# Gated cross-attention followed by a quantised feed-forward block over eight batches

A Trainium2 kernel in raw Bass, and a series of changes to it. Each change is traced through the code, then its result is given.

The kernel holds the residual `X` for eight batches in SBUF, adds the attention output to it, and then runs a feed-forward block whose operands are scaled and rounded to integers. GELU results go to a ring of three slots; five groups are spilled to DRAM and reloaded into a slot as its earlier contents are consumed. The second product visits the batches as positions 0 to 7: positions below `PLAIN` use ordinary matmuls from `hq`, and later ones use seven half-size products built from sums of blocks. The scalar engine scales the numbers, the vector engine forms sums and adds products and bias into `X`, the tensor engine multiplies, and sync reloads and stores. Order between engines comes from explicit semaphores, several of which GpSimd or the vector engine raises at the start.

## The inputs

The reference program's inputs, by name, type and shape:

~~~text
x: float32 [8, 512, 512]
ctx_1024: float32 [8, 512, 512]
g_xattn: float32 [1]
g_ffn: float32 [1]
L0_xattn_wqg: float32 [512]
L0_xattn_bqg: float32 [512]
L0_xattn_wkg: float32 [512]
L0_xattn_bkg: float32 [512]
L0_xattn_wvg: float32 [512]
L0_xattn_bvg: float32 [512]
L0_xattn_wql: float32 [512]
L0_xattn_bql: float32 [512]
L0_xattn_wkl: float32 [512]
L0_xattn_bkl: float32 [512]
L0_xattn_wvl: float32 [512]
L0_xattn_bvl: float32 [512]
L0_xattn_wp: float32 [512]
L0_xattn_bp: float32 [512]
L0_ffn_w1: float32 [2048, 512]
L0_ffn_b1: float32 [2048]
L0_ffn_w2: float32 [512, 2048]
L0_ffn_b2: float32 [512]
~~~

## The kernel

This version passes the check below. Parts that the changes do not touch are left out, as marked.

~~~python
from contextlib import ExitStack
import concourse.bass as bass
from concourse import mybir
P = 128
F32 = mybir.dt.float32
BF16 = mybir.dt.bfloat16
F16 = mybir.dt.float16
I16 = mybir.dt.int16
ALU = mybir.AluOpType
ACT = mybir.ActivationFunctionType
AX = mybir.AxisListType
EPS = 1e-5
QP = 127.0
MIN_RANGE = 1e-6
MAGIC = 12582912.0
def gated_xattn_ffn(nc, x, ctx, ctxT, gates, cols, turned, b2, rows, blocks, w1T, w2T, out):
    B, N, D = x.shape
    HID = w1T.shape[1]
    NH = D // P
    NT = N // P
    KH = HID // P
    T = B * NT
    SCALE = float(D) ** -0.5
    PIECES = 8
    PW = NH * HID // PIECES
    SLOTS = 3
    CH = 4
    CW = KH // CH * N
    SPILLED = B - SLOTS
    MAXIMA = B * CH - 2 + 2 * KH // CH
    PAIR = 2 * P + 1
    PLAIN = 2
    HK = KH // 2
    HN = N // 2
    assert (B, N, D, HID) == (8, 512, 512, 2048)
    x_v = x.rearrange("b (p i) d -> b p i d", i=NT)
    ctx_v = ctx.rearrange("b (p i) d -> b p i d", i=NT)
    out_v = out.rearrange("b (p i) d -> b p i d", i=NT)
    w1_v = w1T.rearrange("(k p) (a n) -> p k a n", p=P, a=PIECES // NH)
    w2_v = w2T.rearrange("(q k p) n -> q p k n", p=P, q=PIECES)
    spill = nc.dram_tensor("spilled_hidden", (SPILLED * CH, P, CW), F32, kind="Internal").ap()
    with ExitStack() as es:
        def sb(name, shape, dt):
            return es.enter_context(nc.sbuf_tensor(name, shape, dt))
        def sem(name):
            return es.enter_context(nc.semaphore(name))
        X = sb("X", [P, B, NT, D], F32)
        w1q = sb("w1q", [P, NH * HID], BF16)
        w2q = sb("w2q", [P, KH * D], F16)
        ring = sb("ring", [P, SLOTS * CH, CW], F32)
        mid = sb("mid", [P, 3072], F32)
        ident = sb("ident", [P, P], F32)
        small = sb("small", [P, 528], F32)
        taken = [0]
        def part(n):
            taken[0] += n
            assert taken[0] <= 528
            return small[:, taken[0] - n:taken[0]]
# ... lines 59 to 76 left out
        def cut(n):
            place[0] += n
            assert place[0] <= 2 * CH * CW
            return flat[:, place[0] - n:place[0]]
# ... lines 81 to 83 left out
        RUNS = NT * NH // 2 - 1
# ... lines 85 to 115 left out
        WQ, BQ, WV, BV = \
            [[colv[:, (4 * g + c) * NH:(4 * g + c + 1) * NH] for g in range(2)] for c in range(4)]
        WP = colv[:, 8 * NH:9 * NH]
        B1 = colv[:, 9 * NH:9 * NH + KH]
        PS = es.enter_context(nc.psum_tensor("PS", [P, 8, 512], F32))
# ... lines 121 to 127 left out
        OUT_BANK = [0, 1, 6, 7]
        def spread(bank):
            return PS[:, bank, 0:P]
        H_BANK = [0, 1, 2, 3, 6, 7]
        def hidden_bank(s, h):
            return H_BANK[(KH * s + h) % len(H_BANK)]
        assert KH * SLOTS % len(H_BANK) == 0
        psX = PS[:, 4:6, :].bitcast(BF16).rearrange("p a (k n) -> p (a k) n", n=N)
        cols_in, gates_in, rows_in, blocks_in, b2_in = (sem(n) for n in
            ("cols_in", "gates_in", "rows_in", "blocks_in", "b2_in"))
        spread_done, scaled = sem("spread_done"), sem("scaled")
        x_in = [sem(f"x_in{b}") for b in range(B)]
        k_in = [sem(f"k_in{s}") for s in range(2)]
        cT_in = [sem(f"cT_in{s}") for s in range(2)]
        first_in = sem("first_in")
        w1_in = [sem(f"w1_in{k}") for k in range(NH)]
        w2_in = [sem(f"w2_in{n}") for n in range(2)]
        zeroed = sem("zeroed")
        ident_ready = sem("ident_ready")
        ones_ready = sem("ones_ready")
        consts = sem("consts")
        tanh_ready = sem("tanh_ready")
        setup = sem("setup")
        bn_done, aggr_done, ln_step, nmr_done = (sem(n) for n in ("bn_done", "aggr_done", "ln_step", "nmr_done"))
        q_done, ks_step, g_done, sk_done, rh_done = (sem(n) for n in
            ("q_done", "ks_step", "g_done", "sk_done", "rh_done"))
        yf_done, x0_done = sem("yf_done"), sem("x0_done")
        w1a_step = sem("w1a_step")
        kc_done, ya_done, w1v_done = sem("kc_done"), sem("ya_done"), sem("w1v_done")
        a_done, aT_done, L_done, r_done = (sem(n) for n in ("a_done", "aT_done", "L_done", "r_done"))
        gw_done, s_done, exp_done = (sem(n) for n in ("gw_done", "s_done", "exp_done"))
        rz_done, rw_done, en_done, t_done, tn_done, tl_done = (sem(n) for n in
            ("rz_done", "rw_done", "en_done", "t_done", "tn_done", "tl_done"))
        m_done, c_done, row_done = (sem(n) for n in ("m_done", "c_done", "row_done"))
        o_done, x2_done, nm_done, sq_done, mxd_done = (sem(n) for n in
            ("o_done", "x2_done", "nm_done", "sq_done", "mxd_done"))
        early_step = sem("early_step")
        first_rz, first_rw = sem("first_rz"), sem("first_rw")
        ve_done, last_ve, rstd_done = sem("ve_done"), sem("last_ve"), sem("rstd_done")
        w1_step, w1y_done, w1q_done = (sem(n) for n in ("w1_step", "w1y_done", "w1q_done"))
        w1_all, w2_all, x_all, h_all = (sem(n) for n in ("w1_all", "w2_all", "x_all", "h_all"))
        w2_step, w2y_done, w2q_done = (sem(n) for n in ("w2_step", "w2y_done", "w2q_done"))
        xs_step, xs_pow, scales = (sem(n) for n in ("xs_step", "xs_pow", "scales"))
        y_done, xq_done, xT_done, xqT_done = (sem(n) for n in ("y_done", "xq_done", "xT_done", "xqT_done"))
        h_done, gelu_done, hm_done = (sem(n) for n in ("h_done", "gelu_done", "hm_done"))
        spilled = [sem(f"spilled{s}") for s in range(SLOTS)]
        back_in = [[sem(f"back_in{s}_{c}") for c in range(CH)] for s in range(SLOTS)]
        hs_step, hscale = sem("hs_step"), sem("hscale")
        b2_done, xb_done, hy_done, hq_done = (sem(n) for n in ("b2_done", "xb_done", "hy_done", "hq_done"))
        hq_used = [sem(f"hq_used{c}") for c in range(CH - 1)]
        product_done = sem("product_done")
        hq_half = sem("hq_half")
        weight_sums, t1_done, multiplied, added = (sem(n) for n in ("weight_sums", "t1_done", "multiplied", "added"))
        a11_done, a12_done, a22_done, s1_done, s2_done, s3_done, s4_done = (sem(n) for n in
            ("a11_done", "a12_done", "a22_done", "s1_done", "s2_done", "s3_done", "s4_done"))
        out_done, stored = sem("out_done"), sem("stored")
        def keys(b, i, a, h):
            return k_sb[b % 2][:, i, a, h * (P + 1):h * (P + 1) + P]
        def key_tile(b, i):
            k = k_sb[b % 2][:, i]
            return bass.AP(tensor=k.tensor, offset=k.offset, ap=[k.ap[0], [PAIR, NH // 2], [P + 1, 2], [1, P]])
        def key_loads(b):
            return 48 * (b // 2) + 48
        def loads(b):
            return 16 * (b // 2) + 16
        def wait(eng, semaphore, n):
            if n > 0:
                eng.wait_ge(semaphore, n)
        def groups(eng, body):
            for g in range(B):
                body(g, g % SLOTS, g // SLOTS, g == B - 1)
        def positions(eng, body):
            for p in range(B):
                body(p, (p + SPILLED) % B, (p + SPILLED) % SLOTS, p // SLOTS, p % 2)
        def place_of(p):
            return (p + SPILLED) % B, (p + SPILLED) % SLOTS
        def numbers(p, rows, k):
            y = ring16[:, place_of(p)[1] * CH + 2 * k:place_of(p)[1] * CH + 2 * k + 2, 0:CW]
            return y.rearrange("p c (k n) -> p c k n", n=N)[:, :, :, HN * rows:HN * rows + HN]
        def own(p, c):
            return blocks_r[:, place_of(p)[1] * CH + c, CW:2 * CW].rearrange("p (k n) -> p k n", n=HN)
        def split(operand):
            return operand.rearrange("p (c k) n -> p c k n", c=2)
        def A11(p):
            return own(p, 0)
        def S1(p):
            return own(p, 1)
        def S2(p):
            return own(p, 2)
        def A12(p):
            return own(p, 3)
        def S4(p):
            return blocks_h[:, 0]
        def S3(p):
            return blocks_h[:, 1 + 2 * (p % 2)]
        def A22(p):
            return blocks_h[:, 2]
        LAST_BANK = (3, 4, 6)
        def bank_of(p, n):
            return LAST_BANK[n] if p == B - 1 else 3 * (p % 2) + n
        def sums_of(p, n):
            if (p, n) == (B - 1, 1):
                return PS[:, 4:6, 0:HN]
            return PS[:, bank_of(p, n), :].rearrange("p (j n) -> p j n", j=2)
        def quarter_of(p, rows, cols):
            return X[:, place_of(p)[0], 2 * rows:2 * rows + 2, HN * cols:HN * cols + HN]
        def order(p):
            first = [(p, 1), (p, 5)] + ([(p - 1, 4)] if p > PLAIN else []) + [(p, 6), (p, 2)]
            return first + ([(p, 3), (p, 7)] if p < B - 1 else [(p, 7), (p, 3), (p, 4)])
        TURN = {product: n + 1 for n, product in enumerate(m for p in range(PLAIN, B) for m in order(p))}
        def count(p):
            return p - PLAIN + 1
        block = es.enter_context(nc.Block())
        @block.sync
        def _(sp):
            def load_x(b):
                sp.dma_start(X[:, b, :, :], x_v[b]).then_inc(x_in[b], 16)
# ... lines 245 to 252 left out
            def load_cT(b):
                wait(sp, o_done, 4 * (b - 1))
                sp.dma_start(cT_sb[b % 2], ctxT[b]).then_inc(cT_in[b % 2], 16)
            def load_w1(k):
                sp.dma_start(w_stage.rearrange("p (k a n) -> p k a n", k=NH, n=PW)[:, k], w1_v[:, k]).then_inc(w1_in[k], 16)
            def load_w2(q):
                if q < PIECES - 1:
                    sp.wait_ge(w1q_done, q + 1)
                else:
                    sp.wait_ge(w1v_done, 1)
                sp.dma_start(w_stage[:, bass.ds(q * PW, PW)].rearrange("p (k n) -> p k n", n=D),
                             w2_v[q]).then_inc(w2_in[2 * q // PIECES], 16)
# ... lines 265 to 277 left out
            for b in range(2, B):
                if b + 1 < B:
                    load_k(b + 1)
                if b + 2 < B:
                    load_x(b + 2)
                load_cT(b)
                if b == 2:
                    load_w1(3)
            for q in range(PIECES):
                load_w2(q)
            for g in range(SPILLED):
                for c in range(CH):
                    sp.wait_ge(gelu_done, KH * g + (c + 1) * KH // CH + len(H_BANK))
                    sp.dma_start(spill[g * CH + c], ring[:, (g % SLOTS) * CH + c, :]).then_inc(spilled[g % SLOTS], 16)
            for p in range(B):
                g = (p - 1 + SPILLED) % B
                if p > PLAIN:
                    sp.wait_ge(added, TURN[p - 1, 4])
                    sp.dma_start(out_v[g], X[:, g, :, :]).then_inc(stored, 16)
                if p + SLOTS < B:
                    for c in range(CH):
                        if p < PLAIN:
                            sp.wait_ge(hq_done, KH * p + (c + 1) * KH // CH)
                        elif c == 0:
                            sp.wait_ge(s2_done, count(p))
                            sp.wait_ge(s3_done, count(p))
                            sp.wait_ge(multiplied, TURN[p, 1])
                        elif c == 1:
                            sp.wait_ge(multiplied, TURN[p, 5])
                        elif c == 2:
                            sp.wait_ge(a22_done, count(p))
                            sp.wait_ge(s4_done, count(p))
                            sp.wait_ge(multiplied, TURN[p, 6])
                        else:
                            sp.wait_ge(multiplied, TURN[p, 2])
                        if p == 0 and c == 0:
                            for n in range(SLOTS):
                                sp.wait_ge(spilled[n], 16 * CH * len(range(n, SPILLED, SLOTS)) + 1)
                        sp.dma_start(ring[:, place_of(p)[1] * CH + c, :],
                                     spill[place_of(p + SLOTS)[0] * CH + c]).then_inc(back_in[place_of(p)[1]][c], 16)
                if 1 <= p <= PLAIN:
                    sp.wait_ge(out_done, NT * (p + 2))
                    sp.dma_start(out_v[g], X[:, g, :, :]).then_inc(stored, 16)
            g = place_of(B - 1)[0]
            sp.wait_ge(added, TURN[B - 1, 7])
            sp.dma_start(out_v[g, :, 2:4, HN:D], X[:, g, 2:4, HN:D]).then_inc(stored, 16)
            sp.wait_ge(added, TURN[B - 1, 3])
            sp.dma_start(out_v[g, :, 0:2, :], X[:, g, 0:2, :]).then_inc(stored, 16)
            for j in range(2):
                sp.wait_ge(added, TURN[B - 1, 4] + j)
                sp.dma_start(out_v[g, :, 2 + j, 0:HN], X[:, g, 2 + j, 0:HN]).then_inc(stored, 16)
            sp.wait_ge(stored, 16 * (B - 1 + 4))
        @block.gpsimd
        def _(pool):
            for semaphore in [xqT_done, hm_done, product_done] + spilled + hq_used + [a for c in back_in for a in c]:
                pool.sem_inc(semaphore, 1)
            nc.gpsimd.memset(ident[:, :], 0.0).then_inc(zeroed, 1)
            nc.gpsimd.memset(half[:, :], -0.5).then_inc(consts, 1)
            nc.gpsimd.memset(sel, 0.0).then_inc(zeroed, 1)
            nc.gpsimd.memset(first_row, 0.0).then_inc(zeroed, 1)
# ... lines 338 to 365 left out
            def key_rows(b):
                pool.wait_ge(kc_done, b - 1)
                nc.gpsimd.tensor_tensor(Rh[0:64, :], Rh[0:64, :], rowc[0:64, :], ALU.mult).then_inc(rh_done, 1)
            def weighted(b):
                pool.wait_ge(rz_done, b + 1)
                nc.gpsimd.tensor_tensor(rw[:, :], rZ[:, :], wp2[:, :], ALU.mult).then_inc(rw_done, 1)
                pool.wait_ge(rw_done, b + 1)
                for j in range(2 * NH):
                    nc.gpsimd.tensor_scalar(E_sb[:, j, :], E_sb[:, j, :], rw[:, j:j + 1], 1.0,
                                            ALU.mult, ALU.mult).then_inc(en_done, 1)
# ... lines 376 to 386 left out
            def quantise_w1(q):
                pool.wait_ge(w1_step, 4 * NH + 4)
                w = w_stage[:, q * PW:q * PW + PW]
                nc.gpsimd.tensor_scalar(w, w, ISW1, MAGIC, ALU.mult, ALU.add).then_inc(w1y_done, 1)
                pool.wait_ge(w1y_done, q + 1)
                nc.gpsimd.tensor_scalar(w1q[:, q * PW:q * PW + PW], w, -MAGIC, 1.0, ALU.add, ALU.mult).then_inc(w1q_done, 1)
# ... lines 393 to 440 left out
        def _(act):
# ... lines 442 to 448 left out
            def squares(b, tiles):
# ... lines 450 to 452 left out
                if b < B - 2:
                    act.wait_ge(x2_done, 4 * b + 4)
                    nc.scalar.activation(nmean[:, 4 * b:4 * b + 4], sums[:, 4 * b:4 * b + 4], ACT.Copy,
                                         scale=-1.0 / D).then_inc(nm_done, 4)
                for i in tiles:
                    t = 4 * b + i
                    if b >= B - 2:
                        act.wait_ge(x2_done, t + 1)
                        nc.scalar.activation(nmean[:, t:t + 1], sums[:, t:t + 1], ACT.Copy,
                                             scale=-1.0 / D).then_inc(nm_done, 1)
                    act.wait_ge(nm_done, t + 1)
                    nc.scalar.activation(out[:, i, :], X[:, b, i, :], ACT.Square, bias=nmean[:, t:t + 1],
                                         accum_out=ssq[:, t:t + 1]).then_inc(sq_done, 1)
            def weights_out(b):
                act.wait_ge(t_done, b + 1)
                wait(act, c_done, b)
                for g in range(2):
                    nc.scalar.activation(Tn_sb[:, NH * g:NH * g + NH, :], psT[:, NH * g:NH * g + NH, :],
                                         ACT.Copy).then_inc(tn_done, 1)
            def key_copy(b):
                act.wait_ge(sk_done, b + 1)
                act.wait_ge(r_done, b)
                nc.scalar.activation(Rh[0:64, :], psK, ACT.Identity, scale=1.0, bias=acol[0:64, 64:65]).then_inc(kc_done, 1)
            def left_rows(b):
                act.wait_ge(aT_done, b + 1)
                wait(act, r_done, b)
                nc.scalar.activation(L_sb[0:64, :], psA, ACT.Copy).then_inc(L_done, 1)
            def local_out(b):
                wait(act, o_done, 4 * (b - 1))
                for h in range(NH):
                    nc.scalar.activation(M_sb[b % 2][:, h, :], psT[:, NH + h, :], ACT.Copy,
                                         scale=WV[1][:, h:h + 1]).then_inc(tl_done, 1)
            def normalise(b):
                act.wait_ge(nmr_done, b + 1)
                wait(act, g_done, b - 1)
                for i in range(NT if b > 1 else 2):
                    nc.scalar.activation(q_sb[b % 2][:, i].rearrange("p h d -> p (h d)"), X[:, b, i, :], ACT.Identity,
                                         scale=rstd1[:, i:i + 1], bias=nmr1[:, i:i + 1]).then_inc(q_done, 1)
            def exponentials(b):
                wait(act, t_done, b)
# ... lines 493 to 497 left out
            def quantise_last_w1():
                act.wait_ge(w1_step, 4 * NH + 4)
                w = w_stage[:, (PIECES - 1) * PW:PIECES * PW]
                nc.scalar.activation(w, w, ACT.Copy, scale=ISW1, bias=MAGIC).then_inc(w1a_step, 1)
                act.wait_ge(w1a_step, 1)
                nc.scalar.activation(w1q[:, (PIECES - 1) * PW:PIECES * PW], w, ACT.Copy, scale=1.0,
# ... lines 504 to 507 left out
            for g in range(2):
                for h in range(NH):
                    nc.scalar.activation(W2o[:, NH * g + h, :], PS[:, 2 + g, h * P:(h + 1) * P], ACT.Copy,
                                         scale=WQ[g][:, h:h + 1]).then_inc(scaled, 1)
            left_rows(0)
            normalise(1)
            exponentials(0)
            for g in range(2):
                nc.scalar.activation(bvb[:, NH * g:NH * g + NH, :],
                                     BV[g].rearrange("p (h r) -> p h r", r=1).to_broadcast([P, NH, P]),
                                     ACT.Copy).then_inc(scaled, 1)
            nc.scalar.activation(bpt, psC, ACT.Copy, scale=tg[:, 0:1]).then_inc(scaled, 1)
            for b in range(B):
                weights_out(b)
# ... lines 522 to 532 left out
                elif b == B - 1:
                    squares(b - 1, range(NT - 1, NT))
                    quantise_last_w1()
                    squares(b, range(NT))
                else:
                    squares(b, range(NT))
            nc.scalar.preload_act_table(ACT.Gelu)
# ... lines 540 to 542 left out
            for k in (1, 3):
                nc.scalar.activation(ring16[:, 3, k * N:(k + 1) * N], PS[:, 2 + k, :], ACT.Copy,
                                     scale=ISX).then_inc(ya_done, 1)
            act.wait_ge(scales, 1)
            def group(g, s, turn, last):
                act.wait_ge(spilled[s], 16 * CH * turn + 1)
                for h in range(KH):
                    c = h // (KH // CH)
                    if h == 0:
                        act.wait_ge(hm_done, turn * (CH * SLOTS) + 1)
                    if g == 1 and h == KH // 2:
                        act.wait_ge(xT_done, 3)
                    if g == 2 and h % (KH // CH) == 0:
                        act.wait_ge(w2q_done, c + 1)
                    act.wait_ge(h_done, KH * g + h + 1)
                    nc.scalar.activation(ring[:, s * CH + c, (h % CH) * N:(h % CH + 1) * N], PS[:, hidden_bank(s, h), :], ACT.Gelu,
                                         scale=SC1, bias=bias1[:, h:h + 1]).then_inc(gelu_done, 1)
            groups(act, group)
            act.wait_ge(h_done, KH * B)
            act.dma_start(b2t, b2.to_broadcast([P, D])).then_inc(b2_in, 16)
            act.wait_ge(hscale, 1)
            for k in range(2 * KH // CH):
                c, n = k // (KH // CH), k % (KH // CH)
                a = N // 2 if k == 0 else 0
                nc.scalar.activation(hq16[:, c, n, a:N], ring[:, (SPILLED % SLOTS) * CH + c, n * N + a:(n + 1) * N],
                                     ACT.Copy, scale=ISH).then_inc(hy_done, 1)
            def chunk(s, turn, c):
                act.wait_ge(back_in[s][c], 16 * turn + 1)
                nc.scalar.activation(ring16[:, s * CH + c, 0:CW], ring[:, s * CH + c, :], ACT.Copy,
                                     scale=ISH).then_inc(hy_done, KH // CH)
            def rows_of(p):
                for c in range(2 if p == 0 else 0, CH):
                    chunk(place_of(p)[1], p // SLOTS, c)
            def plain_a12(p):
                act.wait_ge(hy_done, KH * p + KH)
                nc.scalar.activation(split(A12(p)), numbers(p, 0, 1), ACT.Copy).then_inc(a12_done, 1)
            def plain_a22(p):
                if p == PLAIN:
                    act.wait_ge(hq_used[2], PLAIN + 1)
                else:
                    act.wait_ge(multiplied, TURN[p - 1, 4])
                nc.scalar.activation(split(A22(p)), numbers(p, 1, 1), ACT.Copy).then_inc(a22_done, 1)
            for p in range(PLAIN + 1):
                rows_of(p)
            plain_a12(PLAIN)
            for p in range(PLAIN + 1, B):
                rows_of(p)
                plain_a22(p - 1)
# ... lines 591 to 593 left out
        def _(dve):
            V = nc.vector
            dve.sem_inc(out_done, 2 * NT)
            def normalise(b):
                dve.wait_ge(nmr_done, b + 1)
                for i in (2, 3):
                    V.tensor_scalar(q_sb[b % 2][:, i].rearrange("p h d -> p (h d)"), X[:, b, i, :], rstd1[:, i:i + 1],
                                    nmr1[:, i:i + 1], ALU.mult, ALU.add).then_inc(q_done, 1)
            def tile_statistics(b, tiles):
                for i in tiles:
                    if i == 0:
                        dve.wait_ge(first_in if b == 0 else x_in[b], 16)
                        wait(dve, aggr_done, 4 * b)
                    if b == 0 and i == 2:
                        dve.wait_ge(x_in[0], 16)
                    V.bn_stats(st[:, i, :], X[:, b, i, :]).then_inc(bn_done, 1)
            def joined_statistics(b):
                wait(dve, nmr_done, b)
                for i in range(NT):
                    dve.wait_ge(bn_done, 4 * b + i + 1)
                    V.bn_aggr(mv[:, i, :], st[:, i, :]).then_inc(aggr_done, 1)
            def statistics(b):
                tile_statistics(b, range(NT))
                joined_statistics(b)
# ... lines 618 to 633 left out
            def key_rows(b):
                dve.wait_ge(sk_done, b + 1)
                wait(dve, r_done, b)
                V.scalar_tensor_tensor(Rh[0:64, :], psK, acol[0:64, 64:65], rowc[0:64, :], ALU.add,
                                       ALU.mult).then_inc(rh_done, 1)
            def scores(b):
                dve.wait_ge(r_done, b + 1)
                dve.wait_ge(gw_done, 2 * b + 2)
                for j in range(2 * NH):
                    V.tensor_tensor_reduce(S_sb[:, j, :], S_sb[:, j, :], psR[:, j, :], -SCALE, 3.0e38, ALU.add, ALU.min,
                                           nb[:, j:j + 1]).then_inc(s_done, 1)
            def largest_square(b):
                dve.wait_ge(sq_done, 4 * b + 4)
                V.tensor_reduce(mxd[:, 4 * b:4 * b + 4], sq_sb, AX.X, ALU.max).then_inc(mxd_done, 1)
# ... lines 648 to 654 left out
            def w1_max(pieces):
                for n in pieces:
                    dve.wait_ge(w1_in[n // 4], 16)
                    V.tensor_reduce(w1max[:, n:n + 1], w_stage[:, n * HID // 4:(n + 1) * HID // 4], AX.X, ALU.max,
                                    apply_absolute_value=True).then_inc(w1_step, 1)
# ... lines 660 to 666 left out
            def w2_max(k):
                dve.wait_ge(w2_in[k // 2], 16 * PIECES // 2)
                V.tensor_reduce(w2max4[:, k:k + 1], w_stage[:, k * CW:(k + 1) * CW], AX.X, ALU.max,
                                apply_absolute_value=True).then_inc(w2_step, 1)
            def reciprocals(b):
                dve.wait_ge(exp_done, 8 * b + 8)
                wait(dve, rw_done, b)
                V.reciprocal(rZ[:, :], Z[:, :]).then_inc(rz_done, 1)
            def weighted(b):
                dve.wait_ge(rz_done, b + 1)
                V.tensor_tensor(rw[:, :], rZ[:, :], wp2[:, :], ALU.mult).then_inc(rw_done, 1)
                dve.wait_ge(rw_done, b + 1)
                for j in range(2 * NH):
                    V.tensor_scalar(E_sb[:, j, :], E_sb[:, j, :], rw[:, j:j + 1], None, ALU.mult).then_inc(en_done, 1)
            def half_weighted(g):
                heads = slice(NH * g, NH * g + NH)
                dve.wait_ge(exp_done, NH * g + NH)
                V.reciprocal(rZ[:, heads], Z[:, heads]).then_inc(first_rz if g == 0 else rz_done, 1)
                dve.wait_ge(first_rz if g == 0 else rz_done, 1)
                V.tensor_tensor(rw[:, heads], rZ[:, heads], wp2[:, heads], ALU.mult).then_inc(first_rw if g == 0 else rw_done, 1)
                dve.wait_ge(first_rw if g == 0 else rw_done, 1)
                for j in range(NH * g, NH * g + NH):
                    V.tensor_scalar(E_sb[:, j, :], E_sb[:, j, :], rw[:, j:j + 1], None, ALU.mult).then_inc(en_done, 1)
            def constant_row(b):
                dve.wait_ge(scaled, 2 * NH + 3)
                dve.wait_ge(c_done, b + 1)
                wait(dve, o_done, 4 * b)
                V.tensor_tensor(c_sb, psC, bpt, ALU.add).then_inc(row_done, 1)
            def value_weights(b):
                dve.wait_ge(tn_done, 2 * b + 1)
                for h in range(NH):
                    dve.wait_ge(tl_done, NH * b + h + 1)
                    V.scalar_tensor_tensor(M_sb[b % 2][:, h, :], psT[:, h, :], WV[0][:, h:h + 1], M_sb[b % 2][:, h, :],
                                           ALU.mult, ALU.add).then_inc(m_done, 1)
            def add_product(b, tiles):
                for i in tiles:
                    dve.wait_ge(o_done, 4 * b + i + 1)
                    V.scalar_tensor_tensor(X[:, b, i, :], PS[:, OUT_BANK[i], :], 1.0, X[:, b, i, :], ALU.mult, ALU.add,
                                           accum_out=sums[:, 4 * b + i:4 * b + i + 1]).then_inc(x2_done, 1)
# ... lines 706 to 793 left out
            def x_scale():
                V.reciprocal(SX, ISX).then_inc(xs_step, 1)
                dve.wait_ge(xs_step, 6)
                V.tensor_tensor(SC1, SX, SW1, ALU.mult).then_inc(xs_step, 1)
                dve.wait_ge(xs_step, 7)
                V.tensor_scalar(bias1[:, :], B1, SC1, None, ALU.mult).then_inc(scales, 1)
            def quantise_first():
                yt = ring16[:, 3, 0:NH * N].rearrange("p (k n) -> p k n", k=NH)
                def shifted(k):
                    V.tensor_scalar(yt[:, k], PS[:, 2 + k, :], ISX, None, ALU.mult).then_inc(y_done, 2)
                def integers(k):
                    if k % 2 == 0:
                        dve.wait_ge(y_done, k + 2)
                    else:
                        dve.wait_ge(ya_done, (k + 1) // 2)
                    V.tensor_copy(xqT[:, 0, k], yt[:, k]).then_inc(x0_done, 1)
# ... lines 810 to 814 left out
                for k in range(1, NH):
                    integers(k)
            def quantise_x(g, s, turn):
                if isinstance(g, int) and g == 2:
                    s = 1
                    dve.wait_ge(xT_done, 2)
                    dve.wait_ge(xq_done, 4)
                else:
                    dve.wait_ge(spilled[s], 16 * CH * turn + 1)
                if isinstance(g, int) and g >= SLOTS:
                    dve.wait_ge(hm_done, CH * (g - SLOTS + 1) + 1)
                dve.wait_ge(xs_step, 8)
                yt = ring16[:, s * CH + 3, 0:NT * D].rearrange("p (i d) -> p i d", i=NT)
# ... lines 828 to 834 left out
            def evacuate(g, s):
                dve.wait_ge(xT_done, g + 1)
                for n in range(2):
                    V.tensor_copy(xqT[:, s, 2 * n:2 * n + 2], psX[:, 2 * n:2 * n + 2]).then_inc(xqT_done, 1)
# ... lines 839 to 866 left out
            V.reciprocal(ISW2, SW2).then_inc(w2_step, 1)
            def group(g, s, turn, last):
                if g > 1 and not last:
                    quantise_x(g + 1, (s + 1) % SLOTS, turn + (s + 1) // SLOTS)
# ... lines 871 to 885 left out
            dve.wait_ge(hs_step, 3)
            V.reciprocal(ISH, SH).then_inc(hscale, 1)
            def finish(p, g, par):
                dve.wait_ge(xb_done, 2 * p + 2)
                for i in range(NT):
                    dve.wait_ge(product_done, NT * p + i + 2)
                    xi = X[:, g, i, :]
                    V.scalar_tensor_tensor(xi, PS[:, par * NT + i, :], SC2, xi, ALU.mult, ALU.add).then_inc(out_done, 1)
            def chunk(p, s, c):
                dve.wait_ge(hy_done, KH * p + (c + 1) * KH // CH)
                if c < CH - 1:
                    dve.wait_ge(hq_used[c], p + 1)
                else:
                    dve.wait_ge(product_done, NT * p + 1)
                V.tensor_copy(hq[:, c].rearrange("p k n -> p (k n)"), ring16[:, s * CH + c, 0:CW]).then_inc(hq_done, KH // CH)
            dve.wait_ge(hscale, 1)
            V.tensor_scalar(hq16[:, 0, 0, 0:N // 2], ring[:, (SPILLED % SLOTS) * CH, 0:N // 2], ISH, None,
                            ALU.mult).then_inc(hq_half, 1)
            dve.wait_ge(hq_half, 1)
            V.tensor_copy(hq[:, 0, 0, 0:N // 2], hq16[:, 0, 0, 0:N // 2]).then_inc(hq_half, 1)
            V.scalar_tensor_tensor(SC2, SH, SW2, tg[:, 1:2], ALU.mult, ALU.mult).then_inc(hs_step, 1)
            for k in range(2 * KH // CH):
                c, n = k // (KH // CH), k % (KH // CH)
                a = N // 2 if k == 0 else 0
                dve.wait_ge(hy_done, k + 1)
                V.tensor_copy(hq[:, c, n, a:N], hq16[:, c, n, a:N]).then_inc(hq_done, 1)
            for c in range(2, CH - 1):
                chunk(0, SPILLED % SLOTS, c)
            dve.wait_ge(hs_step, 4)
            dve.wait_ge(b2_in, 16)
            V.tensor_scalar(b2t, b2t, SC2, None, ALU.mult).then_inc(b2_done, 1)
            def plain_a11(p):
                dve.wait_ge(hy_done, KH * p + KH // 2)
                V.tensor_copy(split(A11(p)), numbers(p, 0, 0)).then_inc(a11_done, 1)
            def first_sum(p):
                dve.wait_ge(hy_done, KH * p + KH)
                V.tensor_tensor(split(S1(p)), numbers(p, 1, 0), numbers(p, 1, 1), ALU.add).then_inc(s1_done, 1)
            def second_sum(p):
                dve.wait_ge(s1_done, count(p))
                V.tensor_tensor(split(S2(p)), split(S1(p)), numbers(p, 0, 0), ALU.subtract).then_inc(s2_done, 1)
            def third_sum(p):
                if p == PLAIN:
                    dve.wait_ge(hq_used[1], PLAIN + 1)
                elif p == PLAIN + 1:
                    dve.wait_ge(product_done, NT * PLAIN + 1)
                else:
                    dve.wait_ge(multiplied, TURN[p - 2, 7])
                V.tensor_tensor(split(S3(p)), numbers(p, 0, 0), numbers(p, 1, 0), ALU.subtract).then_inc(s3_done, 1)
            def fourth_sum(p):
                dve.wait_ge(s2_done, count(p))
                if p == PLAIN:
                    dve.wait_ge(hq_used[0], PLAIN + 1)
                else:
                    dve.wait_ge(multiplied, TURN[p - 1, 3])
                V.tensor_tensor(split(S4(p)), numbers(p, 0, 1), split(S2(p)), ALU.subtract).then_inc(s4_done, 1)
            def add_bias(p, half):
                xg = X[:, place_of(p)[0], 2 * half:2 * half + 2, :]
                V.tensor_tensor(xg, xg, b2t.rearrange("p (i d) -> p i d", i=1).to_broadcast([P, 2, D]),
                                ALU.add).then_inc(xb_done, 1)
            def add_quarter(p, product, bank, rows, cols):
                dve.wait_ge(multiplied, TURN[p, product])
                x = quarter_of(p, rows, cols)
                V.scalar_tensor_tensor(x, sums_of(p, bank), SC2, x, ALU.mult, ALU.add).then_inc(added, 1)
            def plain(p, g, s, par):
                n = p + 1
                chunk(p, s, CH - 1)
                add_bias(p, 0)
                add_bias(p, 1)
                if n < PLAIN:
                    for c in range(CH - 1):
                        chunk(n, (s + 1) % SLOTS, c)
                else:
                    plain_a11(n)
                    dve.wait_ge(weight_sums, 2)
                    V.tensor_tensor(T4, B21, T2, ALU.subtract).then_inc(weight_sums, 1)
                    dve.wait_ge(hq_used[1], PLAIN + 1)
                    V.tensor_tensor(T1, B12, B11, ALU.subtract).then_inc(t1_done, 1)
                    first_sum(n)
                    second_sum(n)
                    add_bias(n, 0)
                    add_bias(n, 1)
                finish(p, g, par)
            def position(p, g, s, turn, par):
                n = p + 1
                if p < PLAIN:
                    plain(p, g, s, par)
                    return
                fourth_sum(p)
                dve.wait_ge(xb_done, 2 * p + 2)
                add_quarter(p, 1, 1, 0, 0)
                third_sum(p)
                add_quarter(p, 5, 2, 1, 1)
                if n < B:
                    add_bias(n, 0)
                if p > PLAIN:
                    add_quarter(p - 1, 4, 1, 1, 0)
                if n < B:
                    plain_a11(n)
                add_quarter(p, 6, 1, 0, 1)
                if n < B:
                    first_sum(n)
                dve.wait_ge(added, TURN[p, 1])
                add_quarter(p, 2, 0, 0, 0)
                if n < B:
                    second_sum(n)
                    dve.wait_ge(added, TURN[p, 6])
                    add_quarter(p, 3, 2, 0, 1)
                    add_bias(n, 1)
                dve.wait_ge(added, TURN[p, 5])
                add_quarter(p, 7, 1, 1, 1)
                if n == B:
                    dve.wait_ge(added, TURN[p, 6])
                    add_quarter(p, 3, 2, 0, 1)
                    for j in range(2):
                        dve.wait_ge(multiplied, TURN[p, 4] + j)
                        x = X[:, g, 2 + j, 0:HN]
                        V.scalar_tensor_tensor(x, sums_of(p, 1)[:, j], SC2, x, ALU.mult, ALU.add).then_inc(added, 1)
            dve.wait_ge(b2_done, 1)
            positions(dve, position)
        @block.tensor
        def _(pe):
            def keep_warm(n, bank=2):
                for _ in range(n):
                    nc.tensor.matmul(PS[:, bank, 0:P], ident[:, :], ident[:, :], start=True, stop=True)
            def across(bank, column):
                return nc.tensor.transpose(spread(bank), column.to_broadcast([P, P]), ident[:, :])
            def gram(b):
                pe.wait_ge(k_in[b % 2], key_loads(b))
                pe.wait_ge(q_done, 4 * b + 4)
                for h in range(NH):
                    if h % 2 == 0:
                        wait(pe, x2_done, 4 * (b - 2) + h // 2 + 1)
                    for i in range(NT):
# ... lines 1019 to 1023 left out
            def key_sums(b):
                wait(pe, s_done, 8 * b)
                pe.wait_ge(ks_step, 3 * b + 3)
                nc.tensor.matmul(psK, sel, ksum.rearrange("p h e -> p (h e)"), start=True, stop=True).then_inc(sk_done, 1)
            def turn_columns(b):
                pe.wait_ge(a_done, b + 1)
                nc.tensor.transpose(psA, acol[:, 0:64], ident[:, :]).then_inc(aT_done, 1)
# ... lines 1031 to 1141 left out
            pe.wait_ge(w1v_done, 1)
            def group(g, s, turn, last):
                for h in range(KH):
                    if g == 1 and h == 1:
# ... lines 1146 to 1173 left out
            def plain(p, par):
                pe.wait_ge(out_done, NT * (p + 1))
                for c in range(CH):
                    pairs = [(k, i) for k in range(KH // CH) for i in range(NT)]
                    if c == CH - 1:
                        pairs = [(k, i) for i in range(NT) for k in range(KH // CH)]
                    for k, i in pairs:
                        kk = c * (KH // CH) + k
                        if p == 0 and kk == 0 and i == 0:
                            pe.wait_ge(hq_half, 2)
                        elif p == 0 and kk == 0 and i == NT // 2:
                            pe.wait_ge(hq_done, 1)
                        elif i == 0:
                            pe.wait_ge(hq_done, KH * p + kk + 1)
                        mm = nc.tensor.matmul(PS[:, par * NT + i, :], hq[:, c, k, i * P:(i + 1) * P], w2v[:, kk, :],
                                              start=(kk == 0), stop=(kk == KH - 1))
                        if kk == KH - 1:
                            mm.then_inc(product_done, 1)
                    if c < CH - 1:
                        mm.then_inc(hq_used[c], 1)
# ... lines 1194 to 1202 left out
            def product_4(p):
                pe.wait_ge(weight_sums, 3)
                pe.wait_ge(a22_done, count(p))
                pe.wait_ge(added, TURN[p, 7])
                product(p, 1, A22(p), T4, False)
            def product_3(p):
                pe.wait_ge(s4_done, count(p))
                pe.wait_ge(added, TURN[p, 5])
                product(p, 2, S4(p), B22, False)
            def product_7(p):
                pe.wait_ge(s3_done, count(p))
                pe.wait_ge(added, TURN[p, 6])
                product(p, 1, S3(p), T3, False)
            def position(p, g, s, turn, par):
                if p < PLAIN:
                    plain(p, par)
                    return
                if p < PLAIN + 2:
                    pe.wait_ge(out_done, NT * (p + 1))
                else:
                    pe.wait_ge(added, TURN[p - 2, 4])
                pe.wait_ge(a11_done, count(p))
                product(p, 1, A11(p), B11, True)
# ... lines 1226 to 1230 left out
                pe.wait_ge(s2_done, count(p))
                pe.wait_ge(added, TURN[p, 1])
                product(p, 1, S2(p), T2, False)
                pe.wait_ge(a12_done, count(p))
# ... lines 1235 to 1243 left out
_OUT = ((8, 512, 512), "float32")
def kernel(**inputs):
# ... lines 1246 to 1250 left out
    B, N, D = v["x"].shape
    NH = D // P
    def vec(n):
        return v["L0_xattn_" + n]
    def col(a):
        return a.reshape(-1, P).T
    def blocks():
        m = np.zeros((2, 32, D), np.float32)
        for g, c in enumerate("gl"):
            for r, n in enumerate(("bk", "wk", "bk")):
                for h in range(NH):
                    m[g, NH * r + h, h * P:(h + 1) * P] = vec(n + c)[h * P:(h + 1) * P]
        return m.reshape(64, D)
# ... lines 1264 to 1287 left out
    args = [nc.dram_tensor(n, a.shape, mb.dt.from_np(a.dtype), kind="ExternalInput").ap() for n, a in arrays.items()]
    args.append(nc.dram_tensor("out_0", _OUT[0], mb.dt.from_np(np.dtype(_OUT[1])), kind="ExternalOutput").ap())
# ... lines 1290 to 1293 left out
~~~

## The check

Each version is built for the chip and then run in the instruction-level simulator with its race detector on. The run must end, and the outputs must be finite and agree with the reference within bounds. A version can fail by a data race (a PSUM bank conflict among them), a semaphore race, a deadlock, NaN or inf, wrong values, a read of memory that it has not written, or a refusal by the build. The simulator fills memory that was never written with NaN and refuses most reads of bytes that still belong to an earlier tile.

## Change 1, to the kernel above

~~~diff
--- before.py
+++ after.py
@@ -1000,7 +1000,6 @@
                         dve.wait_ge(multiplied, TURN[p, 4] + j)
                         x = X[:, g, 2 + j, 0:HN]
                         V.scalar_tensor_tensor(x, sums_of(p, 1)[:, j], SC2, x, ALU.mult, ALU.add).then_inc(added, 1)
-            dve.wait_ge(b2_done, 1)
             positions(dve, position)
         @block.tensor
         def _(pe):
~~~

The change deletes the vector engine's wait on `b2_done` that stood just before `positions(dve, position)`, leaving the in-place scaling of `b2t` and its increment as they were. Two things are to be checked: whether the first `add_bias` reads `b2t` only after the scaling by `SC2` has completed, and whether the `hy_done` and `product_done` waits in `chunk` order that write before that read.

`V.tensor_scalar(b2t, b2t, SC2, None, ALU.mult).then_inc(b2_done, 1)` is the last vector instruction before `positions`. Position 0 enters `plain`, which runs `chunk(p, s, CH - 1)` and then `add_bias(p, 0)`, whose `tensor_tensor` reads `b2t`. The only waits between the scaling and that read are those inside `chunk`. The Trainium skill's VectorE page says that a read after a write on this engine is not made safe by the DRAIN, so issue order gives no synchronization.

`chunk` waits for `hy_done` at 16 and `product_done` at 1. The 16 come from the scalar engine: 8 from its loop over `k` and 4 + 4 from `rows_of(0)`, which depend on `hscale`, raised before the scaling, and on `back_in` at its initial 1. `product_done` already holds 1 from GpSimd's `sem_inc`. Neither count includes the scaling.

The read of `b2t` is therefore unsynchronized with the write, a data race. On a chip `chunk`'s `tensor_copy` lies between the two, and that page reports that one intervening vector instruction removed the stale read; the broken rule is the race detector's.

Verdict: it fails with a data race.

Result: the version failed with a data race.

~~~text
RaceCondition: Single-core race (core 0)
READ(small) without proper synchronization with prior op WRITE(small) which is DVE instruction #489, but this READ is only synchronized with DVE instructions through #479.
Prior Instruction I-2178 : DVE TensorScalarPtr wait:S[b2_in]>=16 out=[dt.float32@small_set:[[528, 128], [1, 512]]] in=[dt.float32@small_set:[[528, 128], [1, 512]], dt.float32@sc_set+18:[[24, 128], [1, 1]]] op0=AluOpType.mult reverse0=False op1=AluOpType.bypass reverse1=False apply_transpose=False is_tensor_scalar_addr=False is_scalar_tensor_tensor=False is_tensor_tensor_scan=False negate_second_output=False  update:S[b2_done]++1
[cut]
~~~

## Change 2, to the kernel above

~~~diff
--- before.py
+++ after.py
@@ -290,10 +290,6 @@
                     sp.wait_ge(gelu_done, KH * g + (c + 1) * KH // CH + len(H_BANK))
                     sp.dma_start(spill[g * CH + c], ring[:, (g % SLOTS) * CH + c, :]).then_inc(spilled[g % SLOTS], 16)
             for p in range(B):
-                g = (p - 1 + SPILLED) % B
-                if p > PLAIN:
-                    sp.wait_ge(added, TURN[p - 1, 4])
-                    sp.dma_start(out_v[g], X[:, g, :, :]).then_inc(stored, 16)
                 if p + SLOTS < B:
                     for c in range(CH):
                         if p < PLAIN:
@@ -315,10 +311,16 @@
                                 sp.wait_ge(spilled[n], 16 * CH * len(range(n, SPILLED, SLOTS)) + 1)
                         sp.dma_start(ring[:, place_of(p)[1] * CH + c, :],
                                      spill[place_of(p + SLOTS)[0] * CH + c]).then_inc(back_in[place_of(p)[1]][c], 16)
-                if 1 <= p <= PLAIN:
-                    sp.wait_ge(out_done, NT * (p + 2))
+                if p >= 1:
+                    g = place_of(p - 1)[0]
+                    if p <= PLAIN:
+                        sp.wait_ge(out_done, NT * (p + 2))
+                    else:
+                        sp.wait_ge(added, TURN[p - 1, 4])
+                    sp.wait_ge(xb_done, 2 * p)
                     sp.dma_start(out_v[g], X[:, g, :, :]).then_inc(stored, 16)
             g = place_of(B - 1)[0]
+            sp.wait_ge(xb_done, 2 * B)
             sp.wait_ge(added, TURN[B - 1, 7])
             sp.dma_start(out_v[g, :, 2:4, HN:D], X[:, g, 2:4, HN:D]).then_inc(stored, 16)
             sp.wait_ge(added, TURN[B - 1, 3])
~~~

The change issues every output store in sync's position loop after that iteration's reloads from `spill`, and adds `xb_done` waits before those stores and the final ones. Two things are to be checked: whether every wait now ahead of a store can be met without that store having been issued, and whether `xb_done` reaches `2 * p` and `2 * B` with the stored positions' `add_bias` calls counted.

Reloads exist for p below 5, so iterations 3 and 4 are the ones whose stores move behind reloads. Those reloads wait on `s2_done`, `s3_done` and `s4_done` from the vector engine, `a22_done` from the scalar engine and `multiplied` from the tensor engine. For p = 3, `second_sum(3)` runs in vector position 2, the other two sums in position 3, and `plain_a22(3)` follows `rows_of(4)`, whose reload iteration 1 issued. A store raises only `stored`, which sync awaits in its last line. The waits ahead of a store rest on arithmetic and earlier reloads, so they can be met first.

`add_bias` is called in position order. `plain(0)` makes 2 calls, `plain(1)` makes 4, and positions 2 to 6 make 2 each: 16 in all, which is `2 * B`. A count of `2 * p` covers positions 0 to p - 1; at p = 7 the 14 are complete after position 5's calls. `added` at `TURN[p - 1, 4]` still covers the seven products of position p - 1. Seven stores plus four final ones give the awaited 176.

Verdict: it passes the check.

Result: the version passed the check.

## Change 3, to the kernel above

~~~diff
--- before.py
+++ after.py
@@ -566,13 +566,13 @@
                 a = N // 2 if k == 0 else 0
                 nc.scalar.activation(hq16[:, c, n, a:N], ring[:, (SPILLED % SLOTS) * CH + c, n * N + a:(n + 1) * N],
                                      ACT.Copy, scale=ISH).then_inc(hy_done, 1)
-            def chunk(s, turn, c):
+            def chunk(s, turn, c, n):
                 act.wait_ge(back_in[s][c], 16 * turn + 1)
                 nc.scalar.activation(ring16[:, s * CH + c, 0:CW], ring[:, s * CH + c, :], ACT.Copy,
-                                     scale=ISH).then_inc(hy_done, KH // CH)
+                                     scale=ISH).then_inc(hy_done, n)
             def rows_of(p):
-                for c in range(2 if p == 0 else 0, CH):
-                    chunk(place_of(p)[1], p // SLOTS, c)
+                for c in range(CH - 1 if p == 0 else 0, CH):
+                    chunk(place_of(p)[1], p // SLOTS, c, KH // 2 if p == 0 else KH // CH)
             def plain_a12(p):
                 act.wait_ge(hy_done, KH * p + KH)
                 nc.scalar.activation(split(A12(p)), numbers(p, 0, 1), ACT.Copy).then_inc(a12_done, 1)
~~~

The change makes the scalar engine's `rows_of(0)` convert only the last chunk, with one `hy_done` increment of `KH // 2` in place of two of `KH // CH`. Two things are to be checked: whether `ring16` holds the scaled numbers of position 0's chunk 2 when the vector `chunk` copies it to `hq`, and whether each `hy_done` threshold still implies that the data its waiter reads is written.

The scalar loop over `k` runs 8 times with `c` equal to 0 or 1, so it converts only chunks 0 and 1, into `hq16`. Chunk 2 of position 0 was converted by `rows_of(0)`, whose range is now `CH - 1` to `CH`: only chunk 3. The vector engine still runs `chunk(0, SPILLED % SLOTS, c)` for `c` = 2 and copies `ring16[:, s * CH + c, 0:CW]` to `hq`. For `p` below `PLAIN` sync waits for `hq_done` before it reloads a `ring` chunk, a sign that `ring16` lies over `ring`; the bytes copied are GELU's unscaled fp32 results read as 16-bit numbers.

`hy_done` reaches 8 after the loop and jumps to 16 when chunk 3's activation completes. The vector wait for chunk 2 is `KH * p + (c + 1) * KH // CH` = 12, which that jump satisfies although the activation wrote only chunk 3. The waits at 1 to 8 and at 16 still match their data, and the total per position stays 16.

The copy comes after GELU's writes, so no race arises. The tensor engine multiplies garbage in `hq[:, 2]`, and `finish` adds it to `X[:, 5]`, so position 0's output has wrong values.

Verdict: it gives wrong values.

Result: the version gave wrong values.

~~~text
output 0 (8, 512, 512): relative error 3.530e+01 (under 2e-2 is asked for); farthest at (5, 281, 215): 1660.87109375 for 1.9631975889205933
~~~

## Change 4, to the kernel above

~~~diff
--- before.py
+++ after.py
@@ -29,7 +29,7 @@
     SPILLED = B - SLOTS
     MAXIMA = B * CH - 2 + 2 * KH // CH
     PAIR = 2 * P + 1
-    PLAIN = 2
+    PLAIN = 1
     HK = KH // 2
     HN = N // 2
     assert (B, N, D, HID) == (8, 512, 512, 2048)
@@ -144,6 +144,7 @@
         w2_in = [sem(f"w2_in{n}") for n in range(2)]
         zeroed = sem("zeroed")
         ident_ready = sem("ident_ready")
+        warm_ready = sem("warm_ready")
         ones_ready = sem("ones_ready")
         consts = sem("consts")
         tanh_ready = sem("tanh_ready")
@@ -176,7 +177,7 @@
         b2_done, xb_done, hy_done, hq_done = (sem(n) for n in ("b2_done", "xb_done", "hy_done", "hq_done"))
         hq_used = [sem(f"hq_used{c}") for c in range(CH - 1)]
         product_done = sem("product_done")
-        hq_half = sem("hq_half")
+        hq_half, third_block = sem("hq_half"), sem("third_block")
         weight_sums, t1_done, multiplied, added = (sem(n) for n in ("weight_sums", "t1_done", "multiplied", "added"))
         a11_done, a12_done, a22_done, s1_done, s2_done, s3_done, s4_done = (sem(n) for n in
             ("a11_done", "a12_done", "a22_done", "s1_done", "s2_done", "s3_done", "s4_done"))
~~~

The change sets `PLAIN` to 1, so position 1 leaves the `plain` path for the seven-product path, and creates semaphores `warm_ready` and `third_block`. Two things are to be checked: whether `S3(1)`, now block 3 of `blocks_h`, is written only after `plain(0)` has finished reading `hq`, and whether position 1's products enter PSUM bank 3 only after `finish` has read it, given `out_done`'s initial `2 * NT`.

`third_sum(1)` waits for `hq_used[1]` at 2, a count about chunk 1, while it writes block 3. On the vector queue it stands behind `finish(0)`, which waits for `product_done` at 2, 3, 4 and 5. The initial 1 plus the four closing matmuls of `plain(0)` make 5, and the last of those matmuls is the last read of `hq`. By the Trainium skill's TensorE page matmuls complete in program order, so every read of `hq` is over before `S3(1)` is written. `S3(2)` is block 1, behind the same 5.

`plain(0)` fills banks 0 to 3. The tensor engine's wait at position 1, `out_done` at 8, is met by the initial 8 and orders nothing. `bank_of(1, n)` is 3, 4, 5; products 1 and 6 use bank 4 and product 5 bank 5. Bank 3 belongs to product 2, which `order` places after product 6. Product 6 waits for `added` at `TURN[1, 1]` = 1, raised by `add_quarter(1, 1, 1, 0, 0)`, queued behind `finish(0)` on the strictly FIFO vector engine. Bank 3 has been read by then. Position 2's wait for 12 is met by 8 plus `finish(0)`'s 4.

Verdict: it passes the check.

Result: the version passed the check.
